# A change to a kernel

A Trainium2 kernel in Tile for eight cores. Each change is traced through the code before it is run; then its result is given, and at the end why.

## The inputs

From the reference program:

~~~python
kernel_name = 'mk_seq_postln_d1_jaxref_r8_c66989'
~~~

The reference program's inputs, by name, type and shape, before any split over the cores:

~~~text
L0_attn_x: bfloat16 [2, 1024, 128]
L0_attn_qkv_w: bfloat16 [384, 128]
L0_attn_qkv_b: bfloat16 [384]
L0_attn_out_w: bfloat16 [128, 128]
L0_attn_out_b: bfloat16 [128]
L0_ffn_ln1_weight: bfloat16 [128]
L0_ffn_ln1_bias: bfloat16 [128]
L0_ffn_ln2_weight: bfloat16 [128]
L0_ffn_ln2_bias: bfloat16 [128]
L0_ffn_qkv_weight: bfloat16 [256, 128]
L0_ffn_proj_weight: bfloat16 [128, 128]
L0_ffn_router_weight: bfloat16 [128, 8]
L0_ffn_moe_w1: bfloat16 [8, 128, 512]
L0_ffn_moe_w2: bfloat16 [8, 512, 128]
~~~

## The kernel

This version passes the check below.

~~~python
import numpy as np
import ml_dtypes
import concourse.bass as bass
import concourse.tile as tile
from concourse import mybir
from concourse.kernels.custom_comms.mesh import tile_mesh_allgather_device
F32 = mybir.dt.float32
BF16 = mybir.dt.bfloat16
ACTF = mybir.ActivationFunctionType
OP = mybir.AluOpType
AX = mybir.AxisListType
GROUPS = [list(range(8))]
EPS = 1e-5
CAP = 640.0
def input_shard_spec():
    return {}
def _tables():
    bf = ml_dtypes.bfloat16
    slopes = 0.5 ** np.arange(16, dtype=np.float64)
    idx = np.arange(128)
    eye = np.eye(128)
    upper = (idx[:, None] < idx[None, :]).astype(np.float64)
    center = eye - 1.0 / 128.0
    sq = np.concatenate([eye, upper, np.ones((128, 128)), center], axis=1).astype(bf)
    dec = np.exp(-slopes[None, :, None] * np.abs(idx[:, None, None] - idx[None, None, :]))
    dec = dec.reshape(128, 2048).astype(bf)
    fq = np.stack([np.exp(-slopes[None, :] * (128 - idx[:, None])), np.exp(-slopes[None, :] * idx[:, None])], axis=2)
    mask = (((idx[:, None] % 32) // 8) == np.arange(4)[None, :]) / np.sqrt(8.0)
    stat = np.concatenate([fq.reshape(128, 32), mask], axis=1).astype(np.float32)
    per = np.zeros((8, 128, 224 + 16), np.float32)
    for c in range(8):
        f = np.zeros((128, 7, 16, 2))
        for t in range(1, 8):
            if c + t < 8:
                f[:, t - 1, :, 0] = np.exp(-slopes[None, :] * (128 * (t - 1) + idx[:, None]))
            else:
                f[:, t - 1, :, 1] = np.exp(-slopes[None, :] * (128 * (8 - t) - idx[:, None]))
        per[c, :, :224] = f.reshape(128, 224)
        before = (np.arange(8) < c).astype(np.float32)
        per[c, :, 224:232] = before
        per[c, :, 232:240] = 1.0
    return sq, dec, stat, per
def kernel(tc, ins, outs):
    nc = tc.nc
    out = outs[0]
    ins = {k: v[:] for k, v in ins.items()}
    x = ins["L0_attn_x"]
    sq_np, dec_np, stat_np, per_np = _tables()
    sq_d = nc.inline_tensor(sq_np, name="tab_sq")
    dec_d = nc.inline_tensor(dec_np, name="tab_dec")
    stat_d = nc.inline_tensor(stat_np, name="tab_stat")
    per_d = nc.inline_tensor(per_np, name="tab_per")
    pid = nc.sync.partition_id()
    with (
        nc.allow_non_contiguous_dma("small vectors"),
        nc.allow_low_precision("bf16 matmul operands"),
        tc.sbuf_pool(name="const", bufs=1) as cp,
        tc.sbuf_pool(name="work", bufs=2) as wp,
        tc.sbuf_pool(name="probs", bufs=3) as pp,
        tc.psum_pool(name="ps_s", bufs=2) as ps_s,
        tc.psum_pool(name="ps_a", bufs=1) as ps_a,
        tc.psum_pool(name="ps_m", bufs=3) as ps_m,
    ):
        def ct(shape, dt, name):
            return cp.tile(shape, dt, name=name)
        def mt(shape, dt, name):
            return ps_m.tile(shape, dt, name=name, tag="m")
        qw_n = ct([128, 3, 128], BF16, "qw_n")
        nc.scalar.dma_start(out=qw_n[:], in_=ins["L0_attn_qkv_w"].rearrange("(a p) d -> p a d", p=128))
        sq = ct([128, 512], BF16, "sq")
        nc.scalar.dma_start(out=sq[:], in_=sq_d[:])
        ident, upper, ones, center = (sq[:, i * 128:(i + 1) * 128] for i in range(4))
        xn = []
        for t in range(8):
            xt_ = ct([128, 2, 128], BF16, f"xn{t}")
            off = ((pid + t) % 8) * 128
            nc.sync.dma_start(out=xt_[:], in_=x[:, bass.ds(off, 128), :].rearrange("b p d -> p b d"))
            xn.append(xt_)
        stat = ct([128, 36], F32, "stat")
        nc.gpsimd.dma_start(out=stat[:], in_=stat_d[:])
        rows = ct([8, 128], BF16, "rows")
        nc.gpsimd.memset(rows[:], 0.0)
        qb = ins["L0_attn_qkv_b"].rearrange("(h e d) -> e h d", e=3, d=8)
        nc.gpsimd.dma_start(out=rows[0:1, :].rearrange("p (h d) -> p h d", d=8), in_=qb[0:1])
        nc.gpsimd.dma_start(out=rows[1:2, :].rearrange("p (h d) -> p h d", d=8), in_=qb[2:3])
        for r, nm in enumerate(["L0_ffn_ln1_weight", "L0_ffn_ln1_bias", "L0_ffn_ln2_weight", "L0_ffn_ln2_bias"]):
            nc.gpsimd.dma_start(out=rows[2 + r:3 + r, :], in_=ins[nm].unsqueeze(0))
        orow = ct([1, 128], BF16, "orow")
        nc.gpsimd.dma_start(out=orow[:], in_=ins["L0_attn_out_b"].unsqueeze(0))
        per = ct([128, 240], F32, "per")
        nc.sync.dma_start(out=per[:], in_=per_d[bass.ds(pid, 1)].rearrange("o p f -> (o p) f"))
        dec = ct([128, 2, 1024], BF16, "dec")
        nc.scalar.dma_start(out=dec[:].rearrange("p a f -> p (a f)"), in_=dec_d[:])
        ow_n = ct([128, 128], BF16, "ow_n")
        nc.sync.dma_start(out=ow_n[:], in_=ins["L0_attn_out_w"])
        w2_n = ct([128, 2, 128], BF16, "w2_n")
        nc.sync.dma_start(out=w2_n[:], in_=ins["L0_ffn_qkv_weight"].rearrange("(a p) d -> p a d", p=128))
        pw_n = ct([128, 128], BF16, "pw_n")
        nc.sync.dma_start(out=pw_n[:], in_=ins["L0_ffn_proj_weight"])
        rw_b = ct([128, 8], BF16, "rw_b")
        nc.sync.dma_start(out=rw_b[:], in_=ins["L0_ffn_router_weight"])
        m1 = ct([128, 8, 512], BF16, "m1")
        nc.sync.dma_start(out=m1[:], in_=ins["L0_ffn_moe_w1"].rearrange("e d f -> d e f"))
        m2 = ct([128, 8, 4, 128], BF16, "m2")
        nc.sync.dma_start(out=m2[:], in_=ins["L0_ffn_moe_w2"].rearrange("e (c p) d -> p e c d", p=128))
        fq = stat[:, 0:32].rearrange("p (h s) -> p h s", s=2)
        mask4 = stat[:, 32:36]
        ftab = per[:, 0:224].rearrange("p (t h s) -> p t h s", t=7, h=16)
        mhalf = ct([128, 1], F32, "mhalf")
        nc.gpsimd.memset(mhalf[:], -0.5)
        ps = mt([128, 3, 128], BF16, "ps_qw")
        for a in range(3):
            nc.tensor.transpose(ps[:, a, :], qw_n[:, a, :], ident)
        wT = ct([128, 3, 16, 8], BF16, "wT")
        nc.vector.tensor_copy(wT[:], ps[:].rearrange("p a c -> p (a c)").rearrange("p (h e d) -> p e h d", e=3, d=8))
        wqT, wkT, wvT = (wT[:, i].rearrange("p h d -> p (h d)") for i in range(3))
        psr = mt([128, 8], BF16, "ps_rows")
        nc.tensor.transpose(psr[:], rows[:], ident[0:8, 0:8])
        cols = ct([128, 8], F32, "cols")
        nc.vector.tensor_copy(cols[:], psr[:])
        bq, bv, l1w, l1b, l2w, l2b = (cols[:, i:i + 1] for i in range(6))
        xT = [ct([128, 2, 128], BF16, f"xT{t}") for t in range(8)]
        kT = [ct([128, 2, 128], BF16, f"kT{t}") for t in range(8)]
        qx = [ct([128, 4, 128], BF16, f"qx{b}") for b in range(2)]
        v0 = [ct([128, 16, 9], BF16, f"v0{b}") for b in range(2)]
        vv = [[ct([128, 16, 2, 9], BF16, f"vv{b}_{t}") for t in range(1, 8)] for b in range(2)]
        for b in range(2):
            nc.gpsimd.memset(v0[b][:, :, 8:9], 1.0)
            for t in range(1, 8):
                nc.gpsimd.tensor_copy(vv[b][t - 1][:, :, :, 8:9], ftab[:, t - 1].unsqueeze(3))
        def prep(t):
            p1 = mt([128, 2, 128], BF16, "ps_xt")
            for b in range(2):
                nc.tensor.transpose(p1[:, b, :], xn[t][:, b, :], ident)
            nc.vector.tensor_copy(xT[t][:], p1[:])
            p2 = mt([128, 2, 128], F32, "ps_k")
            nc.tensor.matmul(p2[:].rearrange("p b n -> p (b n)"), wkT, xT[t][:].rearrange("p b n -> p (b n)"), start=True, stop=True)
            nc.vector.tensor_copy(kT[t][:], p2[:])
            if t == 0:
                p3 = mt([128, 2, 128], F32, "ps_q")
                nc.tensor.matmul(p3[:].rearrange("p b n -> p (b n)"), wqT, xT[0][:].rearrange("p b n -> p (b n)"), start=True, stop=True)
                for b in range(2):
                    for s in range(4):
                        nc.vector.tensor_scalar(qx[b][:, s, :], p3[:, b, :], bq, mask4[:, s:s + 1], op0=OP.add, op1=OP.mult)
            p4 = mt([128, 2, 16, 8], F32, "ps_v")
            for b in range(2):
                nc.tensor.matmul(p4[:, b].rearrange("p h d -> p (h d)"), xT[t][:, b, :], wvT, start=True, stop=True)
            for b in range(2):
                if t == 0:
                    nc.vector.tensor_copy(v0[b][:, :, 0:8], p4[:, b])
                else:
                    nc.vector.tensor_tensor(
                        vv[b][t - 1][:, :, :, 0:8],
                        p4[:, b].unsqueeze(2).broadcast_to([128, 16, 2, 8]),
                        ftab[:, t - 1].unsqueeze(3).broadcast_to([128, 16, 2, 8]),
                        op=OP.mult)
        def scores(b, t):
            for g in range(2):
                sp = ps_s.tile([128, 2, 512], F32, name="sp", tag="s")
                for rr in range(2):
                    r = 2 * g + rr
                    nc.tensor.matmul(sp[:, rr, :], kT[t][32 * r:32 * r + 32, b, :],
                                     qx[b][32 * r:32 * r + 32].rearrange("p s n -> p (s n)"), start=True, stop=True)
                pr = pp.tile([128, 8, 128], BF16, name="pr", tag="pr")
                nc.scalar.activation(pr[:].rearrange("p h n -> p (h n)"), sp[:].rearrange("p r n -> p (r n)"), ACTF.Exp)
                if t == 0:
                    pd = wp.tile([128, 8, 128], BF16, name="pd", tag="pd")
                    nc.vector.tensor_mul(pd[:].rearrange("p h n -> p (h n)"), pr[:].rearrange("p h n -> p (h n)"), dec[:, g, :])
                    pr = pd
                for hh in range(8):
                    h = 8 * g + hh
                    if t == 0:
                        nc.tensor.matmul(acc[b][:, h, 18:27], pr[:, hh, :], v0[b][:, h, :], start=(h == 0), stop=(h == 15), skip_group_check=True)
                    else:
                        nc.tensor.matmul(acc[b][:, h, 0:18], pr[:, hh, :], vv[b][t - 1][:, h].rearrange("p s d -> p (s d)"), start=False, stop=(t == 7), skip_group_check=True)
        acc = {}
        def finish_attn(b):
            t1 = wp.tile([128, 16, 2, 9], F32, name="t1", tag="t1")
            nc.vector.tensor_tensor(t1[:], acc[b][:, :, 0:18].rearrange("p h (s d) -> p h s d", s=2),
                                    fq.unsqueeze(3).broadcast_to([128, 16, 2, 9]), op=OP.mult)
            t2 = wp.tile([128, 16, 9], F32, name="t2", tag="t2")
            nc.vector.tensor_add(t2[:], t1[:, :, 0, :], acc[b][:, :, 18:27])
            nc.vector.tensor_add(t2[:], t2[:], t1[:, :, 1, :])
            rc = wp.tile([128, 16, 1], F32, name="rc", tag="rc")
            nc.vector.reciprocal(rc[:], t2[:, :, 8:9])
            o = wp.tile([128, 16, 8], BF16, name="o", tag="o")
            nc.vector.tensor_tensor(o[:], t2[:, :, 0:8], rc[:].broadcast_to([128, 16, 8]), op=OP.mult)
            return o
        def transpose_sb(src, dt, idt, name, evac=None):
            p = mt([128, 128], dt, "ps_" + name)
            nc.tensor.transpose(p[:], src, idt)
            return p
        late = {}
        def late_weights():
            p = mt([128, 4, 128], BF16, "ps_lw")
            nc.tensor.transpose(p[:, 0, :], ow_n[:], ident)
            nc.tensor.transpose(p[:, 1, :], pw_n[:], ident)
            nc.tensor.transpose(p[:, 2, :], w2_n[:, 0, :], ident)
            nc.tensor.transpose(p[:, 3, :], w2_n[:, 1, :], ident)
            lw = ct([128, 4, 128], BF16, "lw")
            nc.vector.tensor_copy(lw[:], p[:])
            late["woT"], late["wpT"] = lw[:, 0, :], lw[:, 1, :]
            w2T = lw[:, 2:4, :].rearrange("p a c -> p (a c)")
            w2s = ct([128, 256], BF16, "w2s")
            nc.vector.tensor_scalar(w2s[:], w2T, l1w, None, op0=OP.mult)
            pc = mt([128, 256], F32, "ps_c")
            nc.tensor.matmul(pc[:], center, w2s[:], start=True, stop=True)
            w2c = ct([128, 256], BF16, "w2c")
            nc.vector.tensor_copy(w2c[:], pc[:])
            late["w2c"] = w2c
            bb = ct([128, 128], BF16, "bb")
            nc.vector.tensor_copy(bb[:], l1b.broadcast_to([128, 128]))
            pb = mt([128, 256], F32, "ps_b")
            nc.tensor.matmul(pb[:], bb[:], w2T, start=True, stop=True)
            b2 = ct([128, 256], F32, "b2")
            nc.vector.tensor_copy(b2[:], pb[:])
            late["b2"] = b2
            bvb = ct([128, 1], BF16, "bvb")
            nc.vector.tensor_copy(bvb[:], bv)
            pt = mt([1, 128], F32, "ps_t")
            nc.tensor.matmul(pt[:], bvb[:], lw[:, 0, :], start=True, stop=True)
            bt = ct([1, 128], BF16, "bt")
            nc.vector.tensor_tensor(bt[:], pt[:], orow[:], op=OP.add)
            late["bt"] = bt
            rwf = ct([128, 8], F32, "rwf")
            nc.vector.tensor_copy(rwf[:], rw_b[:])
            late["rw"] = rwf
            idf = ct([128, 128], F32, "idf")
            nc.vector.tensor_copy(idf[:], ident)
            late["idf"] = idf
        def stats(src, name, two=False):
            st = wp.tile([128, 6], F32, name="st", tag="st")
            nc.vector.bn_stats(st[:], src)
            mv = wp.tile([128, 2], F32, name="mv", tag="mv" + name)
            nc.vector.bn_aggr(mv[:], st[:])
            n = 2 if two else 1
            ve = wp.tile([128, n], F32, name="ve", tag="ve" + name)
            if two:
                nc.vector.tensor_scalar(ve[:, 1:2], mv[:, 1:2], 1.0 + EPS, EPS * EPS, op0=OP.mult, op1=OP.add)
            nc.vector.tensor_scalar(ve[:, 0:1], mv[:, 1:2], EPS, None, op0=OP.add)
            rs = wp.tile([128, n], F32, name="rs", tag="rs" + name)
            nc.gpsimd.tensor_tensor(rs[:], ve[:], mhalf[:].broadcast_to([128, n]), op=OP.pow)
            return mv, rs
        st_ = {0: {}, 1: {}}
        def post_attn(b, o):
            S = st_[b]
            p = transpose_sb(o[:].rearrange("p h d -> p (h d)"), BF16, ident, "oT")
            oT = wp.tile([128, 128], BF16, name="oT", tag="oT")
            nc.vector.tensor_copy(oT[:], p[:])
            xo = xT[0][:, b, :]
            py = mt([128, 128], F32, "ps_y")
            nc.tensor.matmul(py[:], oT[:], late["woT"], start=True, stop=False)
            nc.tensor.matmul(py[:], xo, ident, start=False, stop=False)
            nc.tensor.matmul(py[:], ones[0:1, :], late["bt"][:], start=False, stop=True)
            pyT = mt([128, 128], F32, "ps_yT")
            nc.tensor.matmul(pyT[:], late["woT"], oT[:], start=True, stop=False)
            nc.tensor.matmul(pyT[:], ident, xo, start=False, stop=False)
            nc.tensor.matmul(pyT[:], late["bt"][:], ones[0:1, :], start=False, stop=True)
            yT = wp.tile([128, 128], BF16, name="yT", tag="yT")
            nc.vector.tensor_copy(yT[:], pyT[:])
            mv, rs = stats(py[:], "a", two=True)
            x1 = ct([128, 128], F32, f"x1_{b}")
            nc.vector.tensor_scalar(x1[:], py[:], mv[:, 0:1], rs[:, 0:1], op0=OP.subtract, op1=OP.mult)
            pq = mt([128, 256], F32, "ps_q2")
            nc.tensor.matmul(pq[:], yT[:], late["w2c"][:], start=True, stop=True)
            q2 = ct([128, 8, 4, 8], F32, f"q2_{b}")
            nc.vector.scalar_tensor_tensor(q2[:].rearrange("p g e d -> p (g e d)"), pq[:], rs[:, 1:2], late["b2"][:], op0=OP.mult, op1=OP.add)
            S["x1"], S["q2"] = x1, q2
            o2 = wp.tile([128, 8, 2, 8], BF16, name="o2", tag="o2")
            if b == 0:
                nc.vector.tensor_copy(o2[:], q2[:, :, 3:4, :].broadcast_to([128, 8, 2, 8]))
            else:
                a = st_[0]["q2"]
                dk = wp.tile([128, 8, 1, 8], F32, name="dk", tag="dk")
                nc.vector.tensor_sub(dk[:], q2[:, :, 2:3, :], a[:, :, 2:3, :])
                pr2 = wp.tile([128, 8, 2, 8], F32, name="pr2", tag="pr2")
                nc.vector.tensor_tensor(pr2[:], q2[:, :, 0:2, :], dk[:].broadcast_to([128, 8, 2, 8]), op=OP.mult)
                d = wp.tile([128, 8, 2], F32, name="d", tag="d")
                nc.vector.tensor_reduce(d[:], pr2[:], axis=AX.X, op=OP.add)
                th = wp.tile([128, 8, 2], F32, name="th", tag="th")
                nc.scalar.activation(th[:], d[:], ACTF.Tanh, scale=float(0.5 / np.sqrt(8.0)))
                p1 = wp.tile([128, 8, 2], F32, name="p1", tag="p1")
                nc.vector.tensor_scalar(p1[:], th[:], 0.5, 0.5, op0=OP.mult, op1=OP.add)
                dv = wp.tile([128, 8, 1, 8], F32, name="dv", tag="dv")
                nc.vector.tensor_sub(dv[:], q2[:, :, 3:4, :], a[:, :, 3:4, :])
                tm = wp.tile([128, 8, 2, 8], F32, name="tm", tag="tm")
                nc.vector.tensor_tensor(tm[:], dv[:].broadcast_to([128, 8, 2, 8]), p1[:].unsqueeze(3).broadcast_to([128, 8, 2, 8]), op=OP.mult)
                nc.vector.tensor_tensor(o2[:], tm[:], a[:, :, 3:4, :].broadcast_to([128, 8, 2, 8]), op=OP.add)
            p = transpose_sb(o2[:].rearrange("p g j d -> p (g j d)"), BF16, ident, "o2T")
            o2T = wp.tile([128, 128], BF16, name="o2T", tag="o2T")
            nc.vector.tensor_copy(o2T[:], p[:])
            ph = mt([128, 128], F32, "ps_h")
            nc.tensor.matmul(ph[:], o2T[:], late["wpT"], start=True, stop=True)
            hh = ct([128, 128], F32, f"hh_{b}")
            nc.vector.tensor_add(hh[:], ph[:], x1[:])
            base = ct([128, 128], F32, f"base_{b}")
            nc.gpsimd.tensor_tensor(base[:], hh[:], x1[:], op=OP.add)
            S["base"] = base
            mv, rs = stats(hh[:], "b")
            z = wp.tile([128, 128], F32, name="z", tag="z")
            nc.vector.tensor_scalar(z[:], hh[:], mv[:, 0:1], rs[:, 0:1], op0=OP.subtract, op1=OP.mult)
            p = transpose_sb(z[:], F32, late["idf"][:], "zT")
            x2 = ct([128, 128], BF16, f"x2_{b}")
            nc.vector.tensor_scalar(x2[:], p[:], l2w, l2b, op0=OP.mult, op1=OP.add)
            x2f = wp.tile([128, 128], F32, name="x2f", tag="x2f")
            nc.vector.tensor_scalar(x2f[:], p[:], l2w, l2b, op0=OP.mult, op1=OP.add)
            S["x2"] = x2
            pl = mt([128, 8], F32, "ps_l")
            nc.tensor.matmul(pl[:], x2f[:], late["rw"][:], start=True, stop=True)
            lg = wp.tile([128, 8], F32, name="lg", tag="lg")
            nc.vector.tensor_copy(lg[:], pl[:])
            mx = wp.tile([128, 8], F32, name="mx", tag="mx")
            nc.vector.max(mx[:], lg[:])
            ng = wp.tile([128, 1], F32, name="ng", tag="ng")
            nc.vector.tensor_scalar(ng[:], mx[:, 0:1], mx[:, 1:2], -0.5, op0=OP.add, op1=OP.mult)
            tw = wp.tile([128, 8], F32, name="tw", tag="tw")
            nc.scalar.activation(tw[:], lg[:], ACTF.Tanh, bias=ng[:])
            sel = ct([128, 8], F32, f"sel_{b}")
            nc.vector.tensor_scalar(sel[:], lg[:], mx[:, 1:2], None, op0=OP.is_ge)
            selb = ct([128, 8], BF16, f"selb_{b}")
            nc.vector.tensor_copy(selb[:], sel[:])
            w = ct([128, 8], F32, f"w_{b}")
            nc.vector.tensor_scalar(w[:], tw[:], 0.5, 0.5, op0=OP.mult, op1=OP.add)
            nc.vector.tensor_mul(w[:], w[:], sel[:])
            S["w"] = w
            pc = mt([128, 2, 8], F32, "ps_cnt")
            nc.tensor.matmul(pc[:, 0, :], upper, selb[:], start=True, stop=True)
            nc.tensor.matmul(pc[:, 1, :], ones, selb[:], start=True, stop=True)
            cnt = ct([128, 8], BF16, f"cnt_{b}")
            nc.vector.tensor_copy(cnt[:], pc[:, 1, :])
            pos = ct([128, 8], F32, f"pos_{b}")
            nc.vector.tensor_copy(pos[:], pc[:, 0, :])
            every = ct([128, 8, 8], BF16, f"every_{b}")
            tile_mesh_allgather_device(tc, every[:], cnt[:], "R p f -> S p R f", replica_groups=GROUPS)
            S["pos"], S["every"] = pos, every
        def rank_sum(every, m, name):
            tmp = wp.tile([128, 8, 8], F32, name="rtmp", tag="rtmp")
            nc.vector.tensor_tensor(tmp[:], every[:].rearrange("p r e -> p e r"), m.unsqueeze(1).broadcast_to([128, 8, 8]), op=OP.mult)
            r = wp.tile([128, 8], F32, name=name, tag=name)
            nc.vector.tensor_reduce(r[:], tmp[:], axis=AX.X, op=OP.add)
            return r
        def weights(b):
            S = st_[b]
            pos = S["pos"]
            before, allr = per[:, 224:232], per[:, 232:240]
            r0 = rank_sum(S["every"], before, "r0")
            pf = wp.tile([128, 8], F32, name="pf", tag="pf")
            nc.vector.tensor_add(pf[:], pos[:], r0[:])
            if b == 1:
                r1 = rank_sum(st_[0]["every"], allr, "r1")
                nc.vector.tensor_add(pf[:], pf[:], r1[:])
            wk = ct([128, 8], F32, f"wk_{b}")
            kp = wp.tile([128, 8], F32, name="kp", tag="kp")
            nc.vector.tensor_scalar(kp[:], pf[:], CAP, None, op0=OP.is_lt)
            nc.vector.tensor_mul(wk[:], kp[:], S["w"][:])
            S["wk"] = wk
        fin = ct([128, 2, 128], BF16, "fin")
        def moe(b):
            S = st_[b]
            am = ct([128, 128], F32, f"am_{b}")
            acts = []
            for e2 in range(4):
                g = ps_s.tile([128, 2, 4, 128], F32, name="g", tag="s")
                for j in range(2):
                    for c in range(4):
                        nc.tensor.matmul(g[:, j, c, :], m1[:, 2 * e2 + j, 128 * c:128 * c + 128], S["x2"][:], start=True, stop=True)
                ac = pp.tile([128, 2, 4, 128], BF16, name="ac", tag="ac")
                nc.scalar.activation(ac[:].rearrange("p j c n -> p (j c n)"), g[:].rearrange("p j c n -> p (j c n)"), ACTF.Gelu)
                acts.append(ac)
                p = mt([128, 2, 128], F32, "ps_e")
                for j in range(2):
                    for c in range(4):
                        nc.tensor.matmul(p[:, j, :], ac[:, j, c, :], m2[:, 2 * e2 + j, c, :], start=(c == 0), stop=(c == 3))
                for j in range(2):
                    e = 2 * e2 + j
                    prev = S["base"] if e == 0 else am
                    nc.vector.scalar_tensor_tensor(am[:], p[:, j, :], S["wk"][:, e:e + 1], prev[:], op0=OP.mult, op1=OP.add)
            mv, rs = stats(am[:], "c")
            nc.vector.tensor_scalar(fin[:, b, :], am[:], mv[:, 0:1], rs[:, 0:1], op0=OP.subtract, op1=OP.mult)
        prep(0)
        acc[0] = ps_a.tile([128, 16, 27], F32, name="acc0", tag="acc")
        for t in range(8):
            if t < 7:
                prep(t + 1)
            scores(0, t)
        late_weights()
        o = finish_attn(0)
        acc[1] = ps_a.tile([128, 16, 27], F32, name="acc1", tag="acc")
        post_attn(0, o)
        for t in range(8):
            scores(1, t)
        o = finish_attn(1)
        post_attn(1, o)
        weights(0)
        moe(0)
        weights(1)
        moe(1)
        gat = ct([128, 8, 2, 128], BF16, "gat")
        tile_mesh_allgather_device(tc, gat[:].rearrange("p r s d -> p r (s d)"), fin[:].rearrange("p s d -> p (s d)"), "R p f -> S p R f", replica_groups=GROUPS)
        for b, eng in ((0, nc.sync), (1, nc.scalar)):
            eng.dma_start(out=out[b].rearrange("(r p) d -> p r d", p=128), in_=gat[:, :, b, :])
~~~

## The check

Each version is built for the chip and then run in the instruction-level simulator with its race detector on. The run must end, and the outputs must be finite and agree with the reference within bounds. A version can fail by a data race, a semaphore race, a deadlock, NaN or inf, wrong values, a read of memory that it has not written, or a refusal by the build. The simulator fills memory that was never written with NaN and refuses most reads of bytes that still belong to an earlier tile. Tile gives a tile its slot at its first write; tiles of one tag take their slots in the order in which the code first writes them, while other ready work may be reordered; a deadlock over slots is found when the kernel is built.

## Change 1, to the kernel above

~~~diff
--- before.py
+++ after.py
@@ -14,6 +14,10 @@
 CAP = 640.0
 def input_shard_spec():
     return {}
+def _slots(c):
+    pair = (c & 4) | ((c & 2) ^ 2)
+    quad = (c & 4) ^ 4
+    return [c, c ^ 1, pair, pair + 1, quad, quad + 1, quad + 2, quad + 3]
 def _tables():
     bf = ml_dtypes.bfloat16
     slopes = 0.5 ** np.arange(16, dtype=np.float64)
@@ -21,31 +25,31 @@
     eye = np.eye(128)
     upper = (idx[:, None] < idx[None, :]).astype(np.float64)
     center = eye - 1.0 / 128.0
-    sq = np.concatenate([eye, upper, np.ones((128, 128)), center], axis=1).astype(bf)
+    head = ((idx[:, None] // 8) == np.arange(16)[None, :]).astype(np.float64)
+    first = np.concatenate([eye, head], axis=1).astype(bf)
+    sq = np.concatenate([upper, np.ones((128, 128)), center], axis=1).astype(bf)
     dec = np.exp(-slopes[None, :, None] * np.abs(idx[:, None, None] - idx[None, None, :]))
     dec = dec.reshape(128, 2048).astype(bf)
     fq = np.stack([np.exp(-slopes[None, :] * (128 - idx[:, None])), np.exp(-slopes[None, :] * idx[:, None])], axis=2)
-    mask = (((idx[:, None] % 32) // 8) == np.arange(4)[None, :]) / np.sqrt(8.0)
-    stat = np.concatenate([fq.reshape(128, 32), mask], axis=1).astype(np.float32)
-    per = np.zeros((8, 128, 224 + 16), np.float32)
+    stat = fq.reshape(128, 32).astype(np.float32)
+    per = np.zeros((8, 128, 224 + 8), np.float32)
     for c in range(8):
         f = np.zeros((128, 7, 16, 2))
-        for t in range(1, 8):
-            if c + t < 8:
-                f[:, t - 1, :, 0] = np.exp(-slopes[None, :] * (128 * (t - 1) + idx[:, None]))
+        for t, j in enumerate(_slots(c)[1:]):
+            if j > c:
+                f[:, t, :, 0] = np.exp(-slopes[None, :] * (128 * (j - c - 1) + idx[:, None]))
             else:
-                f[:, t - 1, :, 1] = np.exp(-slopes[None, :] * (128 * (8 - t) - idx[:, None]))
+                f[:, t, :, 1] = np.exp(-slopes[None, :] * (128 * (c - j) - idx[:, None]))
         per[c, :, :224] = f.reshape(128, 224)
-        before = (np.arange(8) < c).astype(np.float32)
-        per[c, :, 224:232] = before
-        per[c, :, 232:240] = 1.0
-    return sq, dec, stat, per
+        per[c, :, 224:232] = (np.arange(8) < c).astype(np.float32)
+    return first, sq, dec, stat, per
 def kernel(tc, ins, outs):
     nc = tc.nc
     out = outs[0]
     ins = {k: v[:] for k, v in ins.items()}
     x = ins["L0_attn_x"]
-    sq_np, dec_np, stat_np, per_np = _tables()
+    first_np, sq_np, dec_np, stat_np, per_np = _tables()
+    first_d = nc.inline_tensor(first_np, name="tab_first")
     sq_d = nc.inline_tensor(sq_np, name="tab_sq")
     dec_d = nc.inline_tensor(dec_np, name="tab_dec")
     stat_d = nc.inline_tensor(stat_np, name="tab_stat")
@@ -56,41 +60,49 @@
         nc.allow_low_precision("bf16 matmul operands"),
         tc.sbuf_pool(name="const", bufs=1) as cp,
         tc.sbuf_pool(name="work", bufs=2) as wp,
-        tc.sbuf_pool(name="probs", bufs=3) as pp,
+        tc.sbuf_pool(name="probs", bufs=4) as pp,
         tc.psum_pool(name="ps_s", bufs=2) as ps_s,
-        tc.psum_pool(name="ps_a", bufs=1) as ps_a,
-        tc.psum_pool(name="ps_m", bufs=3) as ps_m,
+        tc.psum_pool(name="ps_a", bufs=2) as ps_a,
+        tc.psum_pool(name="ps_m", bufs=2) as ps_m,
     ):
         def ct(shape, dt, name):
             return cp.tile(shape, dt, name=name)
         def mt(shape, dt, name):
             return ps_m.tile(shape, dt, name=name, tag="m")
+        first = ct([128, 144], BF16, "first")
+        nc.scalar.dma_start(out=first[:], in_=first_d[:])
+        ident, head = first[:, 0:128], first[:, 128:144]
         qw_n = ct([128, 3, 128], BF16, "qw_n")
         nc.scalar.dma_start(out=qw_n[:], in_=ins["L0_attn_qkv_w"].rearrange("(a p) d -> p a d", p=128))
-        sq = ct([128, 512], BF16, "sq")
-        nc.scalar.dma_start(out=sq[:], in_=sq_d[:])
-        ident, upper, ones, center = (sq[:, i * 128:(i + 1) * 128] for i in range(4))
-        xn = []
-        for t in range(8):
-            xt_ = ct([128, 2, 128], BF16, f"xn{t}")
-            off = ((pid + t) % 8) * 128
-            nc.sync.dma_start(out=xt_[:], in_=x[:, bass.ds(off, 128), :].rearrange("b p d -> p b d"))
-            xn.append(xt_)
-        stat = ct([128, 36], F32, "stat")
+        qbr = ct([1, 16, 3, 8], BF16, "qbr")
+        nc.scalar.dma_start(out=qbr[:].rearrange("p h e d -> p (h e d)"), in_=ins["L0_attn_qkv_b"].unsqueeze(0))
+        c2 = (pid & 4) + 2 - (pid & 2)
+        c4 = 4 - (pid & 4)
+        c1 = (pid & 6) + 1 - (pid & 1)
+        xn0 = ct([128, 2, 128], BF16, "xn0")
+        nc.sync.dma_start(out=xn0[:], in_=x[:, bass.ds(pid * 128, 128), :].rearrange("b p d -> p b d"))
+        xn1 = ct([128, 2, 128], BF16, "xn1")
+        nc.sync.dma_start(out=xn1[:], in_=x[:, bass.ds(c1 * 128, 128), :].rearrange("b p d -> p b d"))
+        per = ct([128, 232], F32, "per")
+        nc.sync.dma_start(out=per[:], in_=per_d[bass.ds(pid, 1)].rearrange("o p f -> (o p) f"))
+        xn2 = [ct([128, 2, 128], BF16, f"xn2{b}") for b in range(2)]
+        xn4 = [ct([128, 4, 128], BF16, f"xn4{b}") for b in range(2)]
+        dec = ct([128, 2, 1024], BF16, "dec")
+        for b in range(2):
+            nc.sync.dma_start(out=xn2[b][:], in_=x[b, bass.ds(c2 * 128, 256), :].rearrange("(n p) d -> p n d", p=128))
+            nc.sync.dma_start(out=xn4[b][:], in_=x[b, bass.ds(c4 * 128, 512), :].rearrange("(n p) d -> p n d", p=128))
+            if b == 0:
+                nc.sync.dma_start(out=dec[:].rearrange("p a f -> p (a f)"), in_=dec_d[:])
+        stat = ct([128, 32], F32, "stat")
         nc.gpsimd.dma_start(out=stat[:], in_=stat_d[:])
-        rows = ct([8, 128], BF16, "rows")
-        nc.gpsimd.memset(rows[:], 0.0)
-        qb = ins["L0_attn_qkv_b"].rearrange("(h e d) -> e h d", e=3, d=8)
-        nc.gpsimd.dma_start(out=rows[0:1, :].rearrange("p (h d) -> p h d", d=8), in_=qb[0:1])
-        nc.gpsimd.dma_start(out=rows[1:2, :].rearrange("p (h d) -> p h d", d=8), in_=qb[2:3])
+        sq = ct([128, 384], BF16, "sq")
+        nc.gpsimd.dma_start(out=sq[:], in_=sq_d[:])
+        upper, ones, center = (sq[:, i * 128:(i + 1) * 128] for i in range(3))
+        rows = ct([4, 128], BF16, "rows")
         for r, nm in enumerate(["L0_ffn_ln1_weight", "L0_ffn_ln1_bias", "L0_ffn_ln2_weight", "L0_ffn_ln2_bias"]):
-            nc.gpsimd.dma_start(out=rows[2 + r:3 + r, :], in_=ins[nm].unsqueeze(0))
+            nc.gpsimd.dma_start(out=rows[r:r + 1, :], in_=ins[nm].unsqueeze(0))
         orow = ct([1, 128], BF16, "orow")
         nc.gpsimd.dma_start(out=orow[:], in_=ins["L0_attn_out_b"].unsqueeze(0))
-        per = ct([128, 240], F32, "per")
-        nc.sync.dma_start(out=per[:], in_=per_d[bass.ds(pid, 1)].rearrange("o p f -> (o p) f"))
-        dec = ct([128, 2, 1024], BF16, "dec")
-        nc.scalar.dma_start(out=dec[:].rearrange("p a f -> p (a f)"), in_=dec_d[:])
         ow_n = ct([128, 128], BF16, "ow_n")
         nc.sync.dma_start(out=ow_n[:], in_=ins["L0_attn_out_w"])
         w2_n = ct([128, 2, 128], BF16, "w2_n")
@@ -103,95 +115,123 @@
         nc.sync.dma_start(out=m1[:], in_=ins["L0_ffn_moe_w1"].rearrange("e d f -> d e f"))
         m2 = ct([128, 8, 4, 128], BF16, "m2")
         nc.sync.dma_start(out=m2[:], in_=ins["L0_ffn_moe_w2"].rearrange("e (c p) d -> p e c d", p=128))
-        fq = stat[:, 0:32].rearrange("p (h s) -> p h s", s=2)
-        mask4 = stat[:, 32:36]
+        fq = stat[:].rearrange("p (h s) -> p h s", s=2)
         ftab = per[:, 0:224].rearrange("p (t h s) -> p t h s", t=7, h=16)
+        before = per[:, 224:232]
         mhalf = ct([128, 1], F32, "mhalf")
         nc.gpsimd.memset(mhalf[:], -0.5)
+        one_row = ct([1, 128], BF16, "one_row")
+        nc.gpsimd.memset(one_row[:], 1.0)
         ps = mt([128, 3, 128], BF16, "ps_qw")
         for a in range(3):
             nc.tensor.transpose(ps[:, a, :], qw_n[:, a, :], ident)
         wT = ct([128, 3, 16, 8], BF16, "wT")
         nc.vector.tensor_copy(wT[:], ps[:].rearrange("p a c -> p (a c)").rearrange("p (h e d) -> p e h d", e=3, d=8))
         wqT, wkT, wvT = (wT[:, i].rearrange("p h d -> p (h d)") for i in range(3))
-        psr = mt([128, 8], BF16, "ps_rows")
-        nc.tensor.transpose(psr[:], rows[:], ident[0:8, 0:8])
-        cols = ct([128, 8], F32, "cols")
-        nc.vector.tensor_copy(cols[:], psr[:])
-        bq, bv, l1w, l1b, l2w, l2b = (cols[:, i:i + 1] for i in range(6))
-        xT = [ct([128, 2, 128], BF16, f"xT{t}") for t in range(8)]
-        kT = [ct([128, 2, 128], BF16, f"kT{t}") for t in range(8)]
-        qx = [ct([128, 4, 128], BF16, f"qx{b}") for b in range(2)]
+        hm = ct([128, 16, 128], BF16, "hm")
+        nc.vector.tensor_copy(hm[:, 0:8], head[:, 0:8].unsqueeze(2).broadcast_to([128, 8, 128]))
+        nc.gpsimd.tensor_copy(hm[:, 8:16], head[:, 8:16].unsqueeze(2).broadcast_to([128, 8, 128]))
+        xTo = [ct([128, 128], BF16, f"xTo{b}") for b in range(2)]
+        xTg = [{1: ct([128, 1, 128], BF16, f"xTa{b}"), 2: ct([128, 2, 128], BF16, f"xTb{b}"), 4: ct([128, 4, 128], BF16, f"xTc{b}")} for b in range(2)]
+        kTg = [{0: ct([128, 1, 128], BF16, f"kTo{b}"), 1: ct([128, 1, 128], BF16, f"kTa{b}"), 2: ct([128, 2, 128], BF16, f"kTb{b}"), 4: ct([128, 4, 128], BF16, f"kTc{b}")} for b in range(2)]
+        qx = [[ct([128, 8, 128], BF16, f"qx{b}{g}") for g in range(2)] for b in range(2)]
         v0 = [ct([128, 16, 9], BF16, f"v0{b}") for b in range(2)]
         vv = [[ct([128, 16, 2, 9], BF16, f"vv{b}_{t}") for t in range(1, 8)] for b in range(2)]
         for b in range(2):
             nc.gpsimd.memset(v0[b][:, :, 8:9], 1.0)
             for t in range(1, 8):
                 nc.gpsimd.tensor_copy(vv[b][t - 1][:, :, :, 8:9], ftab[:, t - 1].unsqueeze(3))
-        def prep(t):
-            p1 = mt([128, 2, 128], BF16, "ps_xt")
-            for b in range(2):
-                nc.tensor.transpose(p1[:, b, :], xn[t][:, b, :], ident)
-            nc.vector.tensor_copy(xT[t][:], p1[:])
-            p2 = mt([128, 2, 128], F32, "ps_k")
-            nc.tensor.matmul(p2[:].rearrange("p b n -> p (b n)"), wkT, xT[t][:].rearrange("p b n -> p (b n)"), start=True, stop=True)
-            nc.vector.tensor_copy(kT[t][:], p2[:])
-            if t == 0:
-                p3 = mt([128, 2, 128], F32, "ps_q")
-                nc.tensor.matmul(p3[:].rearrange("p b n -> p (b n)"), wqT, xT[0][:].rearrange("p b n -> p (b n)"), start=True, stop=True)
-                for b in range(2):
-                    for s in range(4):
-                        nc.vector.tensor_scalar(qx[b][:, s, :], p3[:, b, :], bq, mask4[:, s:s + 1], op0=OP.add, op1=OP.mult)
-            p4 = mt([128, 2, 16, 8], F32, "ps_v")
-            for b in range(2):
-                nc.tensor.matmul(p4[:, b].rearrange("p h d -> p (h d)"), xT[t][:, b, :], wvT, start=True, stop=True)
-            for b in range(2):
-                if t == 0:
-                    nc.vector.tensor_copy(v0[b][:, :, 0:8], p4[:, b])
+        def group(k):
+            return (0, 1) if k == 0 else (k, k)
+        def prep(b, k):
+            n = max(k, 1)
+            src = {0: xn0[:, b:b + 1, :], 1: xn1[:, b:b + 1, :], 2: xn2[b][:], 4: xn4[b][:]}[k]
+            p1 = mt([128, n, 128], BF16, "ps_xt")
+            for i in range(n):
+                nc.tensor.transpose(p1[:, i, :], src[:, i, :], ident)
+            dst = xTo[b][:].unsqueeze(1) if k == 0 else xTg[b][k][:]
+            nc.vector.tensor_copy(dst, p1[:])
+            p2 = mt([128, n, 128], F32, "ps_k")
+            nc.tensor.matmul(p2[:].rearrange("p n j -> p (n j)"), wkT, dst.rearrange("p n j -> p (n j)"), start=True, stop=True)
+            if k == 0:
+                p3 = mt([128, 128], F32, "ps_q")
+                nc.tensor.matmul(p3[:], wqT, xTo[b][:], start=True, stop=False)
+                nc.tensor.matmul(p3[:], qbr[:, :, 0, :].rearrange("p h d -> p h d"), one_row[:], start=False, stop=True)
+            nc.vector.tensor_copy(kTg[b][k][:], p2[:])
+            if k == 0:
+                qs = ct([128, 128], BF16, f"qs{b}")
+                if b == 0:
+                    nc.scalar.activation(qs[:], p3[:], ACTF.Identity, scale=float(1 / np.sqrt(8.0)))
                 else:
+                    nc.vector.tensor_scalar(qs[:], p3[:], float(1 / np.sqrt(8.0)), None, op0=OP.mult)
+                for g in range(2):
+                    nc.vector.tensor_tensor(qx[b][g][:], qs[:].unsqueeze(1).broadcast_to([128, 8, 128]), hm[:, 8 * g:8 * g + 8], op=OP.mult)
+        def prep_v(b, k):
+            n = max(k, 1)
+            dst = xTo[b][:].unsqueeze(1) if k == 0 else xTg[b][k][:]
+            p4 = mt([128, n, 16, 8], F32, "ps_v")
+            for i in range(n):
+                nc.tensor.matmul(p4[:, i].rearrange("p h d -> p (h d)"), dst[:, i, :], wvT, start=True, stop=True)
+            for i in range(n):
+                if k == 0:
+                    nc.vector.tensor_copy(v0[b][:, :, 0:8], p4[:, 0])
+                else:
+                    t = k + i
                     nc.vector.tensor_tensor(
                         vv[b][t - 1][:, :, :, 0:8],
-                        p4[:, b].unsqueeze(2).broadcast_to([128, 16, 2, 8]),
+                        p4[:, i].unsqueeze(2).broadcast_to([128, 16, 2, 8]),
                         ftab[:, t - 1].unsqueeze(3).broadcast_to([128, 16, 2, 8]),
                         op=OP.mult)
-        def scores(b, t):
-            for g in range(2):
-                sp = ps_s.tile([128, 2, 512], F32, name="sp", tag="s")
-                for rr in range(2):
-                    r = 2 * g + rr
-                    nc.tensor.matmul(sp[:, rr, :], kT[t][32 * r:32 * r + 32, b, :],
-                                     qx[b][32 * r:32 * r + 32].rearrange("p s n -> p (s n)"), start=True, stop=True)
-                pr = pp.tile([128, 8, 128], BF16, name="pr", tag="pr")
-                nc.scalar.activation(pr[:].rearrange("p h n -> p (h n)"), sp[:].rearrange("p r n -> p (r n)"), ACTF.Exp)
+        def kblock(b, t):
+            k = 0 if t == 0 else 1 if t == 1 else 2 if t < 4 else 4
+            return kTg[b][k][:, t - k if k else 0, :]
+        acc = {}
+        def chunk(b, t, g):
+            sp = ps_s.tile([128, 2, 512], F32, name="sp", tag="s")
+            for j in range(2):
+                nc.tensor.matmul(sp[:, j, :], kblock(b, t), qx[b][g][:, 4 * j:4 * j + 4, :].rearrange("p s n -> p (s n)"), start=True, stop=True)
+            pr = pp.tile([128, 8, 128], BF16, name="pr", tag="pr")
+            nc.scalar.activation(pr[:].rearrange("p h n -> p (h n)"), sp[:].rearrange("p r n -> p (r n)"), ACTF.Exp)
+            if t == 0:
+                pd = wp.tile([128, 8, 128], BF16, name="pd", tag="pd")
+                nc.vector.tensor_mul(pd[:].rearrange("p h n -> p (h n)"), pr[:].rearrange("p h n -> p (h n)"), dec[:, g, :])
+                pr = pd
+            if (b, g) not in acc:
+                acc[b, g] = ps_a.tile([128, 8, 27], F32, name=f"acc{b}{g}", tag="a")
+            for hh in range(8):
+                h = 8 * g + hh
                 if t == 0:
-                    pd = wp.tile([128, 8, 128], BF16, name="pd", tag="pd")
-                    nc.vector.tensor_mul(pd[:].rearrange("p h n -> p (h n)"), pr[:].rearrange("p h n -> p (h n)"), dec[:, g, :])
-                    pr = pd
-                for hh in range(8):
-                    h = 8 * g + hh
-                    if t == 0:
-                        nc.tensor.matmul(acc[b][:, h, 18:27], pr[:, hh, :], v0[b][:, h, :], start=(h == 0), stop=(h == 15), skip_group_check=True)
-                    else:
-                        nc.tensor.matmul(acc[b][:, h, 0:18], pr[:, hh, :], vv[b][t - 1][:, h].rearrange("p s d -> p (s d)"), start=False, stop=(t == 7), skip_group_check=True)
-        acc = {}
-        def finish_attn(b):
-            t1 = wp.tile([128, 16, 2, 9], F32, name="t1", tag="t1")
-            nc.vector.tensor_tensor(t1[:], acc[b][:, :, 0:18].rearrange("p h (s d) -> p h s d", s=2),
-                                    fq.unsqueeze(3).broadcast_to([128, 16, 2, 9]), op=OP.mult)
-            t2 = wp.tile([128, 16, 9], F32, name="t2", tag="t2")
-            nc.vector.tensor_add(t2[:], t1[:, :, 0, :], acc[b][:, :, 18:27])
+                    nc.tensor.matmul(acc[b, g][:, hh, 18:27], pr[:, hh, :], v0[b][:, h, :], start=(hh == 0), stop=(hh == 7), skip_group_check=True)
+                else:
+                    nc.tensor.matmul(acc[b, g][:, hh, 0:18], pr[:, hh, :], vv[b][t - 1][:, h].rearrange("p s d -> p (s d)"), start=False, stop=(t == 7), skip_group_check=True)
+        oo = {}
+        def finish_attn(b, g):
+            a = acc[b, g]
+            if g == 0:
+                oo[b] = ct([128, 16, 8], BF16, f"o{b}")
+            t1 = wp.tile([128, 8, 2, 9], F32, name="t1", tag="t1")
+            nc.vector.tensor_tensor(t1[:], a[:, :, 0:18].rearrange("p h (s d) -> p h s d", s=2),
+                                    fq[:, 8 * g:8 * g + 8].unsqueeze(3).broadcast_to([128, 8, 2, 9]), op=OP.mult)
+            t2 = wp.tile([128, 8, 9], F32, name="t2", tag="t2")
+            nc.vector.tensor_add(t2[:], t1[:, :, 0, :], a[:, :, 18:27])
             nc.vector.tensor_add(t2[:], t2[:], t1[:, :, 1, :])
-            rc = wp.tile([128, 16, 1], F32, name="rc", tag="rc")
+            rc = wp.tile([128, 8, 1], F32, name="rc", tag="rc")
             nc.vector.reciprocal(rc[:], t2[:, :, 8:9])
-            o = wp.tile([128, 16, 8], BF16, name="o", tag="o")
-            nc.vector.tensor_tensor(o[:], t2[:, :, 0:8], rc[:].broadcast_to([128, 16, 8]), op=OP.mult)
-            return o
+            nc.vector.tensor_tensor(oo[b][:, 8 * g:8 * g + 8, :], t2[:, :, 0:8], rc[:].broadcast_to([128, 8, 8]), op=OP.mult)
         def transpose_sb(src, dt, idt, name, evac=None):
             p = mt([128, 128], dt, "ps_" + name)
             nc.tensor.transpose(p[:], src, idt)
             return p
         late = {}
         def late_weights():
+            psr = mt([128, 4], BF16, "ps_rows")
+            nc.tensor.transpose(psr[:], rows[:], ident[0:4, 0:4])
+            cols = ct([128, 4], F32, "cols")
+            nc.vector.tensor_copy(cols[:], psr[:])
+            l1w, l1b, l2w, l2b = (cols[:, i:i + 1] for i in range(4))
+            late["l2w"], late["l2b"] = l2w, l2b
+            bvp = mt([128, 1], F32, "ps_bv")
+            nc.tensor.matmul(bvp[:], qbr[:, :, 2, :].rearrange("p h d -> p h d"), one_row[:, 0:1], start=True, stop=True)
             p = mt([128, 4, 128], BF16, "ps_lw")
             nc.tensor.transpose(p[:, 0, :], ow_n[:], ident)
             nc.tensor.transpose(p[:, 1, :], pw_n[:], ident)
@@ -216,7 +256,7 @@
             nc.vector.tensor_copy(b2[:], pb[:])
             late["b2"] = b2
             bvb = ct([128, 1], BF16, "bvb")
-            nc.vector.tensor_copy(bvb[:], bv)
+            nc.vector.tensor_copy(bvb[:], bvp[:])
             pt = mt([1, 128], F32, "ps_t")
             nc.tensor.matmul(pt[:], bvb[:], lw[:, 0, :], start=True, stop=True)
             bt = ct([1, 128], BF16, "bt")
@@ -242,25 +282,27 @@
             nc.gpsimd.tensor_tensor(rs[:], ve[:], mhalf[:].broadcast_to([128, n]), op=OP.pow)
             return mv, rs
         st_ = {0: {}, 1: {}}
-        def post_attn(b, o):
+        def pre_y(b):
+            py = mt([128, 2, 128], F32, "ps_y")
+            xo = xTo[b][:]
+            nc.tensor.matmul(py[:, 0, :], xo, ident, start=True, stop=False, skip_group_check=True)
+            nc.tensor.matmul(py[:, 0, :], ones[0:1, :], late["bt"][:], start=False, stop=False, skip_group_check=True)
+            nc.tensor.matmul(py[:, 1, :], ident, xo, start=False, stop=False, skip_group_check=True)
+            nc.tensor.matmul(py[:, 1, :], late["bt"][:], ones[0:1, :], start=False, stop=False, skip_group_check=True)
+            return py
+        def post_attn(b, pyy):
             S = st_[b]
-            p = transpose_sb(o[:].rearrange("p h d -> p (h d)"), BF16, ident, "oT")
+            p = transpose_sb(oo[b][:].rearrange("p h d -> p (h d)"), BF16, ident, "oT")
             oT = wp.tile([128, 128], BF16, name="oT", tag="oT")
             nc.vector.tensor_copy(oT[:], p[:])
-            xo = xT[0][:, b, :]
-            py = mt([128, 128], F32, "ps_y")
-            nc.tensor.matmul(py[:], oT[:], late["woT"], start=True, stop=False)
-            nc.tensor.matmul(py[:], xo, ident, start=False, stop=False)
-            nc.tensor.matmul(py[:], ones[0:1, :], late["bt"][:], start=False, stop=True)
-            pyT = mt([128, 128], F32, "ps_yT")
-            nc.tensor.matmul(pyT[:], late["woT"], oT[:], start=True, stop=False)
-            nc.tensor.matmul(pyT[:], ident, xo, start=False, stop=False)
-            nc.tensor.matmul(pyT[:], late["bt"][:], ones[0:1, :], start=False, stop=True)
+            nc.tensor.matmul(pyy[:, 1, :], late["woT"], oT[:], start=False, stop=True, skip_group_check=True)
+            nc.tensor.matmul(pyy[:, 0, :], oT[:], late["woT"], start=False, stop=True, skip_group_check=True)
+            py, pyT = pyy[:, 0, :], pyy[:, 1, :]
             yT = wp.tile([128, 128], BF16, name="yT", tag="yT")
-            nc.vector.tensor_copy(yT[:], pyT[:])
-            mv, rs = stats(py[:], "a", two=True)
+            nc.vector.tensor_copy(yT[:], pyT)
+            mv, rs = stats(py, "a", two=True)
             x1 = ct([128, 128], F32, f"x1_{b}")
-            nc.vector.tensor_scalar(x1[:], py[:], mv[:, 0:1], rs[:, 0:1], op0=OP.subtract, op1=OP.mult)
+            nc.vector.tensor_scalar(x1[:], py, mv[:, 0:1], rs[:, 0:1], op0=OP.subtract, op1=OP.mult)
             pq = mt([128, 256], F32, "ps_q2")
             nc.tensor.matmul(pq[:], yT[:], late["w2c"][:], start=True, stop=True)
             q2 = ct([128, 8, 4, 8], F32, f"q2_{b}")
@@ -279,13 +321,14 @@
                 nc.vector.tensor_reduce(d[:], pr2[:], axis=AX.X, op=OP.add)
                 th = wp.tile([128, 8, 2], F32, name="th", tag="th")
                 nc.scalar.activation(th[:], d[:], ACTF.Tanh, scale=float(0.5 / np.sqrt(8.0)))
-                p1 = wp.tile([128, 8, 2], F32, name="p1", tag="p1")
-                nc.vector.tensor_scalar(p1[:], th[:], 0.5, 0.5, op0=OP.mult, op1=OP.add)
-                dv = wp.tile([128, 8, 1, 8], F32, name="dv", tag="dv")
-                nc.vector.tensor_sub(dv[:], q2[:, :, 3:4, :], a[:, :, 3:4, :])
+                dvh = wp.tile([128, 8, 1, 8], F32, name="dvh", tag="dvh")
+                nc.vector.tensor_sub(dvh[:], q2[:, :, 3:4, :], a[:, :, 3:4, :])
+                nc.vector.tensor_scalar(dvh[:], dvh[:], 0.5, None, op0=OP.mult)
+                vm = wp.tile([128, 8, 1, 8], F32, name="vm", tag="vm")
+                nc.vector.tensor_add(vm[:], dvh[:], a[:, :, 3:4, :])
                 tm = wp.tile([128, 8, 2, 8], F32, name="tm", tag="tm")
-                nc.vector.tensor_tensor(tm[:], dv[:].broadcast_to([128, 8, 2, 8]), p1[:].unsqueeze(3).broadcast_to([128, 8, 2, 8]), op=OP.mult)
-                nc.vector.tensor_tensor(o2[:], tm[:], a[:, :, 3:4, :].broadcast_to([128, 8, 2, 8]), op=OP.add)
+                nc.vector.tensor_tensor(tm[:], dvh[:].broadcast_to([128, 8, 2, 8]), th[:].unsqueeze(3).broadcast_to([128, 8, 2, 8]), op=OP.mult)
+                nc.vector.tensor_tensor(o2[:], tm[:], vm[:].broadcast_to([128, 8, 2, 8]), op=OP.add)
             p = transpose_sb(o2[:].rearrange("p g j d -> p (g j d)"), BF16, ident, "o2T")
             o2T = wp.tile([128, 128], BF16, name="o2T", tag="o2T")
             nc.vector.tensor_copy(o2T[:], p[:])
@@ -301,9 +344,9 @@
             nc.vector.tensor_scalar(z[:], hh[:], mv[:, 0:1], rs[:, 0:1], op0=OP.subtract, op1=OP.mult)
             p = transpose_sb(z[:], F32, late["idf"][:], "zT")
             x2 = ct([128, 128], BF16, f"x2_{b}")
-            nc.vector.tensor_scalar(x2[:], p[:], l2w, l2b, op0=OP.mult, op1=OP.add)
+            nc.vector.tensor_scalar(x2[:], p[:], late["l2w"], late["l2b"], op0=OP.mult, op1=OP.add)
             x2f = wp.tile([128, 128], F32, name="x2f", tag="x2f")
-            nc.vector.tensor_scalar(x2f[:], p[:], l2w, l2b, op0=OP.mult, op1=OP.add)
+            nc.vector.tensor_scalar(x2f[:], p[:], late["l2w"], late["l2b"], op0=OP.mult, op1=OP.add)
             S["x2"] = x2
             pl = mt([128, 8], F32, "ps_l")
             nc.tensor.matmul(pl[:], x2f[:], late["rw"][:], start=True, stop=True)
@@ -334,6 +377,10 @@
             tile_mesh_allgather_device(tc, every[:], cnt[:], "R p f -> S p R f", replica_groups=GROUPS)
             S["pos"], S["every"] = pos, every
         def rank_sum(every, m, name):
+            if m is None:
+                r = wp.tile([128, 8], F32, name=name, tag=name)
+                nc.vector.tensor_reduce(r[:], every[:].rearrange("p r e -> p e r"), axis=AX.X, op=OP.add)
+                return r
             tmp = wp.tile([128, 8, 8], F32, name="rtmp", tag="rtmp")
             nc.vector.tensor_tensor(tmp[:], every[:].rearrange("p r e -> p e r"), m.unsqueeze(1).broadcast_to([128, 8, 8]), op=OP.mult)
             r = wp.tile([128, 8], F32, name=name, tag=name)
@@ -342,12 +389,11 @@
         def weights(b):
             S = st_[b]
             pos = S["pos"]
-            before, allr = per[:, 224:232], per[:, 232:240]
             r0 = rank_sum(S["every"], before, "r0")
             pf = wp.tile([128, 8], F32, name="pf", tag="pf")
             nc.vector.tensor_add(pf[:], pos[:], r0[:])
             if b == 1:
-                r1 = rank_sum(st_[0]["every"], allr, "r1")
+                r1 = rank_sum(st_[0]["every"], None, "r1")
                 nc.vector.tensor_add(pf[:], pf[:], r1[:])
             wk = ct([128, 8], F32, f"wk_{b}")
             kp = wp.tile([128, 8], F32, name="kp", tag="kp")
@@ -367,7 +413,7 @@
                 ac = pp.tile([128, 2, 4, 128], BF16, name="ac", tag="ac")
                 nc.scalar.activation(ac[:].rearrange("p j c n -> p (j c n)"), g[:].rearrange("p j c n -> p (j c n)"), ACTF.Gelu)
                 acts.append(ac)
-                p = mt([128, 2, 128], F32, "ps_e")
+                p = ps_a.tile([128, 2, 128], F32, name="ps_e", tag="a")
                 for j in range(2):
                     for c in range(4):
                         nc.tensor.matmul(p[:, j, :], ac[:, j, c, :], m2[:, 2 * e2 + j, c, :], start=(c == 0), stop=(c == 3))
@@ -377,20 +423,57 @@
                     nc.vector.scalar_tensor_tensor(am[:], p[:, j, :], S["wk"][:, e:e + 1], prev[:], op0=OP.mult, op1=OP.add)
             mv, rs = stats(am[:], "c")
             nc.vector.tensor_scalar(fin[:, b, :], am[:], mv[:, 0:1], rs[:, 0:1], op0=OP.subtract, op1=OP.mult)
-        prep(0)
-        acc[0] = ps_a.tile([128, 16, 27], F32, name="acc0", tag="acc")
+        prep(0, 0)
+        chunk(0, 0, 0)
+        chunk(0, 0, 1)
+        prep(0, 1)
+        prep_v(0, 0)
+        prep_v(0, 1)
+        chunk(0, 1, 0)
+        chunk(0, 1, 1)
+        prep(0, 2)
+        prep_v(0, 2)
+        chunk(0, 2, 0)
+        chunk(0, 2, 1)
+        prep(0, 4)
+        chunk(0, 3, 0)
+        chunk(0, 3, 1)
+        prep_v(0, 4)
+        chunk(0, 4, 0)
+        chunk(0, 4, 1)
+        late_weights()
+        chunk(0, 5, 0)
+        chunk(0, 5, 1)
+        prep(1, 0)
+        prep_v(1, 0)
+        chunk(0, 6, 0)
+        chunk(0, 6, 1)
+        prep(1, 1)
+        prep_v(1, 1)
+        chunk(0, 7, 0)
+        chunk(0, 7, 1)
+        chunk(1, 0, 0)
+        finish_attn(0, 0)
+        finish_attn(0, 1)
+        chunk(1, 1, 0)
+        prep(1, 2)
+        prep_v(1, 2)
+        chunk(1, 2, 0)
+        chunk(1, 3, 0)
+        prep(1, 4)
+        prep_v(1, 4)
+        chunk(1, 4, 0)
+        chunk(1, 5, 0)
+        chunk(1, 6, 0)
+        chunk(1, 7, 0)
+        py = pre_y(0)
+        post_attn(0, py)
         for t in range(8):
-            if t < 7:
-                prep(t + 1)
-            scores(0, t)
-        late_weights()
-        o = finish_attn(0)
-        acc[1] = ps_a.tile([128, 16, 27], F32, name="acc1", tag="acc")
-        post_attn(0, o)
-        for t in range(8):
-            scores(1, t)
-        o = finish_attn(1)
-        post_attn(1, o)
+            chunk(1, t, 1)
+        finish_attn(1, 0)
+        py = pre_y(1)
+        finish_attn(1, 1)
+        post_attn(1, py)
         weights(0)
         moe(0)
         weights(1)
~~~

### Trace

1. The diff, hunk by hunk.
- `_slots(c)` replaces the rotating block order. `_tables` adds `first` (ident plus head), and shrinks `sq` to 384 columns, `stat` to 32 and `per` to 232.
- Pools: `probs` bufs 4, `ps_a` bufs 2, `ps_m` bufs 2.
- Loads: `qbr`, `xn0`, `xn1`, `xn2[b]` and `xn4[b]` at offsets c1, c2 and c4; `rows` is now [4,128]; `one_row` is new.
- `hm`, `xTo`, `xTg`, `kTg` and `qx[b][g]` replace `xT`, `kT` and `qx`.
- `prep(b, k)` makes K and Q; V moves into a separate `prep_v(b, k)`.
- `chunk(b, t, g)` replaces `scores`; `acc[b, g]` is [128,8,27] on tag "a".
- `finish_attn(b, g)`, `pre_y`, `post_attn`, the tanh rewrite, `rank_sum` with None, and `ps_e` moved to tag "a".
- The driver at the bottom is fully re-sequenced.

2. PSUM space. `ps_s` holds [128,2,512] F32 = 4096 B, two banks, times 2 = 4. `ps_a`: acc is 8·27·4 = 864 B and `ps_e` is 1024 B, so one bank times 2 = 2. `ps_m`: the largest is `ps_v` with n=4, 4·16·8·4 = 2048 B, so one bank times 2 = 2. The total is 8 banks, exactly the Trainium skill's PSUM size.

3. Do the offsets match the tables? For c=0, `_slots` gives [0,1,2,3,4,5,6,7]; c1=1, c2=0+2-0=2, c4=4. For c=3: pair = 0|(2^2) = 0, quad = 4, so [3,2,0,1,4,5,6,7]; c1=2+1-1=2, c2=0+2-2=0, c4=4. For c=7: pair = 4, quad = 0; c1=6+1-1=6, c2=4+2-2=4, c4=0. The greatest ends are 7·128+128, 6·128+256 and 4·128+512, all 1024. They agree and stay inside x.

4. Factors: for j>c, 128(j-c-1)+idx, combined with fq's exp(-s(128-i)), gives distance 128(j-c)+idx-i. For j<c, 128(c-j)-idx with exp(-s·i) gives 128(c-j)+i-idx. Both are right.

5. Q path: `qbr[:, :, 0, :]` is [1,16,8], a one-partition stationary with 128 values; `one_row` is [1,128]. The result adds bq to every column, in the group opened by `start=True` in the same bank. `hm` keeps head h's eight partitions, so a K=128 score matmul gives one head per 128 columns; four heads fill 512 columns, one bank. The scale 1/sqrt(8) is applied in `qs`. This closes.

6. Who writes `v0[0]` before its first read? Its writers are `nc.gpsimd.memset(v0[b][:, :, 8:9], 1.0)` in set-up, and `nc.vector.tensor_copy(v0[b][:, :, 0:8], p4[:, 0])`, which now stands only in `prep_v` with k=0. The reader, in `chunk` with t=0, is `nc.tensor.matmul(acc[b, g][:, hh, 18:27], pr[:, hh, :], v0[b][:, h, :], ...)`, all nine columns.

7. The driver opens with `prep(0, 0)`, `chunk(0, 0, 0)`, `chunk(0, 0, 1)`, `prep(0, 1)`, `prep_v(0, 0)`. Does anything in `prep(0, 0)` fill columns 0:8? It writes `xTo[0]`, `kTg[0][0]`, `qs0` and `qx[0][g]`, and no `v0`. So the first trip, hh=0, h=0, reads columns 0 to 7 of head 0 with only column 8 written. The last trip of `chunk(0, 0, 1)`, h=15, does the same. All sixteen heads of sample 0 read 8 unwritten bf16 values on each partition.

8. Could reordering rescue it? Dependencies follow the order in which the code writes accesses: the later copy in `prep_v(0, 0)` overwrites what the matmuls read, so it is a write after a read and must wait for them. The scheduler can move independent work only. The read therefore precedes the write on every schedule.

9. Which bytes are these? `v0` is a tile of the `const` pool, bufs=1, under its own name `v00`; no earlier tile gave up those bytes. They were never written, and the simulator holds NaN there. Column 8, the denominator, is good; columns 0:8 of the numerator would be NaN and pass through `t2` into `oo[0]`.

10. Other V reads. `chunk(0, 1, g)` follows `prep_v(0, 1)`; t=2 and 3 follow `prep_v(0, 2)`; t=4 to 7 follow `prep_v(0, 4)`. For sample 1, `chunk(1, 0, 0)` follows `prep_v(1, 0)`, t=1 follows `prep_v(1, 1)`, t=2 and 3 follow `prep_v(1, 2)`, and t=4 on follow `prep_v(1, 4)`. Only `v0[0]` is out of order.

11. Slots of tag "a": acc00 and acc01 take both; acc10 is first written in `chunk(1, 0, 0)`, before `finish_attn(0, 0)` in the code. That finish is VectorE work depending only on acc00 after t=7, while `chunk(1, 0, 0)`'s VectorE multiply does not need acc10, so neither awaits the other. acc11 is first written after `finish_attn(0, 1)`. No cycle appears.

12. Tag "m" with two slots: `prep` with k=0 holds p2 and p3 after p1 has been copied out. `post_attn` holds `pyy` and cycles the other slot through `ps_oT`, then `ps_q2`. In `late_weights`, `bvp` is held until `bvb`, whose copy needs nothing later. These close.

13. Written-bits: in `pre_y` only the first matmul has `start=True`; the [:, 1, :] half finds clear bits and overwrites, then adds, as the Trainium skill states for disjoint columns of a bank. In `acc`, only hh=0 at t=0 starts, and columns 0:18 open clear. Sound.

14. Weighing: the one fault found is certain, and comes at the first accumulation matmul of the kernel: `v0[0]`'s value columns are read before `prep_v(0, 0)` writes them. It could be reported as the NaN that fills those bytes, but the first event is the read of never-written memory. The forecast is a failure as an unwritten read, with NaN as the nearest other label.

Verdict before the run: it reads memory that it has not written, or goes out of bounds (chance of passing: 4 in 100).

### Result

The version was refused by the build.

~~~text
AssertionError: matmul: the stationary operand (lhsT) lowers to [[384, 1], [24, 16], [1, 8]], which must be a [K, M] pattern with exactly one free dimension (got 3 dims including the partition dim); slice or rearrange lhsT so its free dims merge (the compiler back end: "RHS AP can only have one free dimension")
~~~

## Trying a fix

The stationary operand may have only one free dimension. `qbr` is [1,16,3,8], so its partition step is 384 and its head step 3·8 = 24. `qbr[:, :, 0, :]` keeps 16 heads at step 24 and 8 values at step 1, which cannot merge; its rearrange changes nothing. The change's new bias matmul in `prep`, first built by `prep(0, 0)`, sets this off; `bvp` in `late_weights` repeats it with index 2. A repair can supply 128 adjacent values. One copy into [1,3,16,8] serves both matmuls and keeps the single contiguous load. Steps 6 to 9 name a second fault, hidden by the refusal: `v0[0]` is read before `prep_v(0, 0)` fills columns 0:8. That call therefore moves before `chunk(0, 0, 0)`.

~~~diff
--- before.py
+++ after.py
@@ -123,4 +123,6 @@
         one_row = ct([1, 128], BF16, "one_row")
         nc.gpsimd.memset(one_row[:], 1.0)
+        qbc = ct([1, 3, 16, 8], BF16, "qbc")
+        nc.vector.tensor_copy(qbc[:], qbr[:].rearrange("p h e d -> p e h d"))
         ps = mt([128, 3, 128], BF16, "ps_qw")
         for a in range(3):
@@ -157,5 +159,5 @@
                 p3 = mt([128, 128], F32, "ps_q")
                 nc.tensor.matmul(p3[:], wqT, xTo[b][:], start=True, stop=False)
-                nc.tensor.matmul(p3[:], qbr[:, :, 0, :].rearrange("p h d -> p h d"), one_row[:], start=False, stop=True)
+                nc.tensor.matmul(p3[:], qbc[:, 0].rearrange("p h d -> p (h d)"), one_row[:], start=False, stop=True)
             nc.vector.tensor_copy(kTg[b][k][:], p2[:])
             if k == 0:
@@ -232,5 +234,5 @@
             late["l2w"], late["l2b"] = l2w, l2b
             bvp = mt([128, 1], F32, "ps_bv")
-            nc.tensor.matmul(bvp[:], qbr[:, :, 2, :].rearrange("p h d -> p h d"), one_row[:, 0:1], start=True, stop=True)
+            nc.tensor.matmul(bvp[:], qbc[:, 2].rearrange("p h d -> p (h d)"), one_row[:, 0:1], start=True, stop=True)
             p = mt([128, 4, 128], BF16, "ps_lw")
             nc.tensor.transpose(p[:, 0, :], ow_n[:], ident)
@@ -425,8 +427,8 @@
             nc.vector.tensor_scalar(fin[:, b, :], am[:], mv[:, 0:1], rs[:, 0:1], op0=OP.subtract, op1=OP.mult)
         prep(0, 0)
+        prep_v(0, 0)
         chunk(0, 0, 0)
         chunk(0, 0, 1)
         prep(0, 1)
-        prep_v(0, 0)
         prep_v(0, 1)
         chunk(0, 1, 0)
~~~

Each slice of `qbc` is 16·8 adjacent values and merges to one free dimension of 128, as `wqT` does. `v0[0]` is complete before its first reader. The copy adds 768 bytes per partition of SBUF and no PSUM; the moved `ps_v` takes a tag "m" slot once `p2` or `p3` is copied out. What remains is that the build stopped early, so the later shapes, the slots of tag "a" and the shared bank in `pre_y` are untried. A pass is likely. Chance of passing: 80 in 100.

The patched version passed the check.

The pass confirms that the copy into `qbc` and the earlier `prep_v(0, 0)` together suffice; neither of the two repairs was run alone, and the patched version was not run on a chip. The patch cures both faults. It gives up the change's placing of `prep_v(0, 0)` behind the first two chunks, and adds a VectorE copy and a small tile. The load of the bias could instead lay it out with `e` ahead of the heads.

## Why change 1 failed

Before the change no bias was a stationary slice of an interleaved tile. Two DMAs laid the q and v biases out as 128 adjacent values in `rows`, a transpose made them columns, and VectorE used `bq` as a per-partition scalar.

The read of `v0[0]` has its own rule: a tile must be written in code order ahead of its reader, because Tile derives dependencies from that order and makes a later write wait for the earlier read. Before the change, `prep(0)` filled the value columns ahead of `scores(0, 0)`. The refusal came before any simulation, so no run showed this fault.

On a chip. The build refuses this version, so no program exists and nothing reaches a chip.

The trace in hindsight. Step 5 went wrong. It called `qbr[:, :, 0, :]` "a one-partition stationary with 128 values" and closed after counting values, without forming the steps. The identity `rearrange("p h d -> p h d")`, beside calls that do write `(h d)`, was a visible sign. The `bvp` line was visited only for its slot, in step 12; its stationary operand was not examined.

Step 14 is false in placing the `v0[0]` read as the first event: the build refuses the version over the stationary operand, so that read is never simulated.

Steps 6 to 9 on that read follow from the printed order, though no run showed its message.

To carry over. When a change feeds a matmul's stationary operand (outside `perf_mode=DoubleRow`) from a slice or a rearranged view of a tile, write out its steps and check that the free dimensions merge into one; the right number of elements is not enough.
